# A change to a kernel

A Trainium2 kernel in raw Bass. Each change is traced through the code before it is run; then its result is given, and at the end why.

## The inputs

The reference program's inputs, by name, type and shape:

~~~text
x: float32 [4, 512, 512]
ctx_2048: float32 [4, 512, 512]
L0_ffn_Wr: float32 [512, 8]
L0_ffn_Wg: float32 [8, 512, 512]
L0_ffn_Wu: float32 [8, 512, 512]
L0_ffn_Wd: float32 [8, 512, 512]
~~~

## The kernel

This version passes the check below. Parts that the changes do not touch are left out, as marked.

~~~python
from contextlib import ExitStack
import concourse.bass as bass
from concourse import mybir
F32 = mybir.dt.float32
F32R = mybir.dt.float32r
BF16 = mybir.dt.bfloat16
I32 = mybir.dt.int32
U32 = mybir.dt.uint32
ALU = mybir.AluOpType
ACT = mybir.ActivationFunctionType
AX_X = mybir.AxisListType.X
ds = bass.ds
P = 128
B, S, D = 4, 512, 512
E, F, TOPK = 8, 512, 2
KC = D // P
TB = S // P
NT = B * TB
HB = TB // 2
LN_EPS = 1e-5
FP8_MAX, ACT_EPS, W_EPS = 448.0, 1e-4, 1e-6
CAP = B * S + P
ZROW = E * CAP
NTILE = (TOPK * B * S + E * (P - 1)) // P
NFULL = TOPK * B * S // P
FLIGHT = 8
T_PAR, T_WREADY, T_ROW, T_PAD, T_FREE, T_LAST, T_LOW, T_TILES, T_END = 0, 40, 80, 120, 128, 136, 138, 139, 140
EXP_MASK = 0x7F800000
MIN_NORMAL = 2.0 ** -6
ROUND_AT = 1.5 * 2.0 ** 20
class Chain:
    def __init__(self, eng, sem, per, i, before=0):
        self.eng, self.sem, self.per, self.start, self.n = eng, sem, per, before + i * per, 0
    def add(self, ins):
        ins.then_inc(self.sem, 1)
        self.n += 1
    def sync(self):
        self.eng.wait_ge(self.sem, self.start + self.n)
    def sync_alone(self, wait_alone):
        wait_alone(self.eng, self.sem, self.start + self.n)
    def link(self, ins):
        self.add(ins)
        self.sync()
    def close(self):
        assert self.n == self.per, (self.n, self.per)
def xattn_moe(nc, x, ctx_in, Wr, Wg, Wu, Wd, out):
    with ExitStack() as ctx:
        def sb(name, shape, dt):
            return ctx.enter_context(nc.sbuf_tensor(name, shape, dt))
        def sem(name):
            return ctx.enter_context(nc.semaphore(name))
        x1 = sb("x1", [P, NT, D], F32)
        wsplit = sb("wsplit", [P, 2, 3, 2, KC, F], F32R)
        wraw = sb("wraw", [P, 2, KC, F], F32)
# ... lines 55 to 64 left out
        before = sb("before", [P, P], BF16)
        ones = sb("ones", [P, P], BF16)
        iot = sb("iot", [P, 64], I32)
        alti = sb("alti", [P, E], I32)
        io = sb("io", [P, 64], F32)
        alt = sb("alt", [P, E], F32)
# ... lines 71 to 74 left out
        stats = sb("stats", [P, 2, TB, 6], F32)
        mv = sb("mv", [P, 2, TB, 2], F32)
        sd = sb("sd", [P, 2, TB], F32)
        rstd = sb("rstd", [P, 2, TB], F32)
        nmr = sb("nmr", [P, 2, TB], F32)
        NB = TB * KC
        xmax = sb("xmax", [P, NB], F32)
        xsc = sb("xsc", [P, NB], F32)
        xinv = sb("xinv", [P, NB], F32)
        cmaxp = sb("cmaxp", [P, NB], F32)
        cmax = sb("cmax", [P, NB], F32)
        csc = sb("csc", [P, NB], F32)
        cinv = sb("cinv", [P, NB], F32)
        rl = sb("rl", [P, TB, E], F32)
        rl2 = sb("rl2", [P, TB, E], F32)
        eq = sb("eq", [P, TB, E], F32)
        top = sb("top", [P, 2, TB], F32)
        pick = sb("pick", [P, 2, TB], F32)
        oh = sb("oh", [P, 2, TB, E], F32)
        selb = sb("selb", [P, TB, E], BF16)
        cum = sb("cum", [P, TB + 1, E], BF16)
        place = sb("place", [P, TB, E], F32)
        slot = sb("slot", [P, TB, 2], F32)
        slot_i = sb("slot_i", [P, TB, 2], I32)
        oh_all = sb("oh_all", [P, 2, NT, E], F32)
        slot_all = sb("slot_all", [P, NT, 2], F32)
        lg_all = sb("lg_all", [P, NT, E], F32)
        m_all = sb("m_all", [P, NT], F32)
        yrow_i = sb("yrow_i", [P, NT, 2], I32)
        wmix = sb("wmix", [P, 2, NT], F32)
        count = sb("count", [P, 4, E], F32)
        tabf = sb("tabf", [P, T_END], F32)
        tab = sb("tab", [P, T_END], I32)
        small = sb("small", [P, 6, NT], F32)
        cT = wsplit[:, 1, 0, :, :, :]
        y2 = (y2_even, wraw[:, 1, :, :])
        rows, hid = magx[:, 0, :], magx[:, 1, :]
        sg, yt = magc[:, 0, :], magc[:, 1, :]
        rT, hT = xT[:, 0, :, :, :], xT[:, 1, :, :, :]
        zero = xq[:, 0, :]
        blank = wsplit[:, 0, 2, 1, 0, :].bitcast(F32)
        fetch_buf = (wraw[:, :, :, :].rearrange("p s k f -> p (s k) f"), cxq)
        spare = ctxq[:, :, :].rearrange("p t d -> p (t d)")
        le = spare[:, 0:NTILE * E].rearrange("p (t e) -> p t e", e=E)
        le2 = spare[:, 512:512 + NTILE * E].rearrange("p (t e) -> p t e", e=E)
        over = spare[:, 1024:1024 + E * NT].rearrange("p (e j) -> p e j", j=NT)
        expo = spare[:, 1152:1152 + NT * E].rearrange("p (t e) -> p t e", e=E)
        expo2 = spare[:, 1280:1280 + NT * E].rearrange("p (t e) -> p t e", e=E)
        ohm = spare[:, 1408:1408 + 2 * NT * E].rearrange("p (a e) -> p a e", e=E)
        ps = [ctx.enter_context(nc.psum_tensor(f"ps{i}", [P, 512], F32)) for i in range(8)]
        ps_T, ps_at, ps_small = ps[0:4], ps[4:6], ps[7]
        ps_g, ps_u, ps_y, ps_hT, ps_rT = ps[0], ps[1], ps[4], ps[5], ps[2]
        def logits_needed(b, lo):
            return b + 1 + (lo > 0)
        def turned_in(j):
            return (ps[6], ps_at[0], ps[6], ps_T[3])[j]
        def choice_bank(b, lo):
            return ps_small if b + 1 < B else ps_T[1 + lo // HB]
        grouped = nc.dram_tensor("grouped", [ZROW + P, D], F32, kind="Internal").ap()
        results = nc.dram_tensor("results", [NTILE * P, D], F32, kind="Internal").ap()
        x_rows = x.rearrange("b s d -> (b s) d")
        out_rows = out.rearrange("b s d -> (b s) d")
        weights = (Wg, Wu, Wd)
        x_loaded, ctx_loaded, wr_loaded = sem("x_loaded"), sem("ctx_loaded"), sem("wr_loaded")
        masks_ready, consts_ready, pool_set = sem("masks_ready"), sem("consts_ready"), sem("pool_set")
        dve_const = sem("dve_const")
        ctx_maxed, ctx_max_all, ctx_scaled = sem("ctx_maxed"), sem("ctx_max_all"), sem("ctx_scaled")
        x_scaled, ctx_quant, x_quant = sem("x_scaled"), sem("ctx_quant"), sem("x_quant")
        ln1_var, ln1_sd, ln1_ready, ln1_done = sem("ln1_var"), sem("ln1_sd"), sem("ln1_ready"), sem("ln1_done")
        ctx_magnified, ctx_biased, ctx_rounded, ctx_ready = sem("ctx_magnified"), sem("ctx_biased"), sem("ctx_rounded"), sem("ctx_ready")
        x_biased, x_rounded, xq_ready = sem("x_biased"), sem("x_rounded"), sem("xq_ready")
        cT_formed, cT_high, cT_low = sem("cT_formed"), sem("cT_high"), sem("cT_low")
        xT_formed, xT_high, xT_low = sem("xT_formed"), sem("xT_high"), sem("xT_low")
        attn_done, x1_ready, x1_stats = sem("attn_done"), sem("x1_ready"), sem("x1_stats")
        ln2_var, ln2_sd, ln2_ready, y2_ready = sem("ln2_var"), sem("ln2_sd"), sem("ln2_ready"), sem("y2_ready")
        yT_formed, yT_ready, logits_done = sem("yT_formed"), sem("yT_ready"), sem("logits_done")
        chosen, ranks_done, slots_ready = sem("chosen"), sem("ranks_done"), sem("slots_ready")
        scattered = sem("scattered")
        w_loaded = [sem("w_loaded0"), sem("w_loaded1")]
        w_split, w_ready = sem("w_split"), sem("w_ready")
        counts_done, pads_ready = sem("counts_done"), sem("pads_ready")
        table_ready, zero_ready = sem("table_ready"), sem("zero_ready")
        padded, rows_loaded = sem("padded"), sem("rows_loaded")
        rT_formed, rT_high, rT_low = sem("rT_formed"), sem("rT_high"), sem("rT_low")
        up_done, silu_done, hid_ready = sem("up_done"), sem("silu_done"), sem("hid_ready")
        hT_formed, hT_high, hT_low = sem("hT_formed"), sem("hT_high"), sem("hT_low")
        tiles_done, yt_ready, yt_stored = sem("tiles_done"), sem("yt_ready"), sem("yt_stored")
        exp_in, exp_done, mix_ready = sem("exp_in"), sem("exp_done"), sem("mix_ready")
        fetched_low = sem("fetched_low")
        fetched_high = [sem(f"fetched_high{s}") for s in range(FLIGHT)]
        low_mixed, row_ready, out_stored = sem("low_mixed"), sem("row_ready"), sem("out_stored")
        blank_ready, results_cleared = sem("blank_ready"), sem("results_cleared")
        waited = sem("waited")
        dve_l, dve_q, dve_a = sem("dve_l"), sem("dve_q"), sem("dve_a")
        dve_r, dve_t, dve_m = sem("dve_r"), sem("dve_t"), sem("dve_m")
        def wait_alone(eng, sem_, value):
            eng.wait_ge(sem_, value)
            eng.sem_inc(waited, 1)
        def table_value(eng, column, low, high=NTILE):
            return eng.value_load(tab[0:1, column:column + 1], min_val=low, max_val=high)
        def pad_expert(eng, e):
            pad = eng.value_load(tab[0:1, T_PAD + e:T_PAD + e + 1], min_val=0, max_val=ZROW - P)
            eng.dma_start(grouped[ds(pad, P), :], zero).then_inc(padded, 16)
        block = ctx.enter_context(nc.Block())
        @block.sync
        def _(sp):
            def load_x(b):
                sp.dma_start(x1[:, TB * b:TB * b + TB, :],
                             x_rows[S * b:S * b + S, :].rearrange("(t p) d -> p t d", p=P)).then_inc(x_loaded, 16)
            def load_ctx(b):
                sp.dma_start(ctxq[:, :, :], ctx_in[b].rearrange("(t p) d -> p t d", p=P)).then_inc(ctx_loaded, 16)
            load_ctx(0)
            load_x(0)
            sp.dma_start(wr[:, :, :], Wr.rearrange("(k p) e -> p k e", p=P)).then_inc(wr_loaded, 16)
            for b in range(1, B):
                sp.wait_ge(x_loaded, 16 * b)
                load_x(b)
            for b in range(1, B):
                sp.wait_ge(cT_formed, TB * b)
                load_ctx(b)
                sp.wait_ge(blank_ready, 1)
                part = NTILE // (B - 1)
                sp.dma_start(results[(b - 1) * part * P:b * part * P, :].rearrange("(t p) d -> p t d", p=P),
                             blank.unsqueeze(1).broadcast_to([P, part, D])).then_inc(results_cleared, 16)
            sp.wait_ge(zero_ready, 1)
            sp.dma_start(grouped[ZROW:ZROW + P, :], zero).then_inc(padded, 16)
            sp.wait_ge(pads_ready, 1)
            for e in range(E // 2):
                pad_expert(sp, e)
            sp.wait_ge(padded, 16 * (E + 1))
            sp.wait_ge(table_ready, 1)
            sp.wait_ge(scattered, 16 * 2 * NT)
            def load_rows(t):
                row = sp.value_load(tab[0:1, ds(T_ROW + t, 1)], min_val=0, max_val=ZROW)
                sp.dma_start(rows, grouped[ds(row, P), :]).then_inc(rows_loaded, 16)
            def store_result(t):
                sp.wait_ge(yt_ready, t + 1)
                sp.dma_start(results[ds(t * P, P), :], yt).then_inc(yt_stored, 16)
            load_rows(0)
            sp.wait_ge(rT_formed, 1)
            load_rows(1)
            sp.wait_ge(rT_formed, 2)
            load_rows(2)
            sp.wait_ge(results_cleared, 16 * (B - 1))
            def rows_and_result(t):
                sp.wait_ge(rT_formed, t + 2)
                load_rows(t + 2)
                store_result(t - 1)
            tiles_ = table_value(sp, T_TILES, NFULL)
            with sp.Fori(1, NFULL - 1) as t:
                rows_and_result(t)
            with sp.Fori(NFULL - 1, NTILE - 1) as t:
                with sp.If(t + 1 < tiles_):
                    rows_and_result(t)
            store_result(table_value(sp, T_LAST, NFULL - 2, NTILE - 2))
            store_result(table_value(sp, T_LAST + 1, NFULL - 1, NTILE - 1))
            with sp.Fori(0, NT) as i:
                sp.wait_ge(row_ready, i + 1)
                sp.dma_start(out_rows[ds(i * P, P), :],
                             x1[:, ds(i, 1), :].rearrange("p a d -> p (a d)")).then_inc(out_stored, 16)
            sp.wait_ge(out_stored, 16 * NT)
        @block.gpsimd
        def _(pool):
# ... lines 238 to 241 left out
            nc.gpsimd.iota(alti[:, :], pattern=[[0, E // 2], [-2, 2]], base=1, channel_multiplier=0).then_inc(pool_set, 1)
            pool.wait_ge(pool_set, 5)
            nc.gpsimd.affine_select(out=ident[:, :], in_=ident[:, :], compare_op=ALU.not_equal, fill=1.0,
                                    base=0, pattern=[[-1, P]], channel_multiplier=1).then_inc(masks_ready, 1)
            nc.gpsimd.affine_select(out=before[:, :], in_=before[:, :], compare_op=ALU.is_gt, fill=0.0,
                                    base=0, pattern=[[1, P]], channel_multiplier=-1).then_inc(masks_ready, 1)
            def load_weights(e, m, stage):
                src = weights[m][ds(e, 1)].rearrange("a (k p) f -> p (a k) f", p=P)
                pool.dma_start(wraw[:, stage, :, :], src).then_inc(w_loaded[stage], 16)
            def split_weights(m, slot_, stage, nth, count_before, last):
                wait_alone(pool, w_loaded[stage], 16 * (nth + 1))
                high, low = wsplit[:, slot_, m, 0, :, :], wsplit[:, slot_, m, 1, :, :]
                nc.gpsimd.tensor_scalar(high, wraw[:, stage, :, :], 1.0, 1.0, ALU.mult, ALU.mult).then_inc(w_split, 1)
                pool.wait_ge(w_split, count_before + 1)
                nc.gpsimd.tensor_tensor(low, wraw[:, stage, :, :], high.bitcast(F32),
                                        ALU.subtract).then_inc(w_split if last is None else w_ready, 1)
                if last is None:
                    wait_alone(pool, w_split, count_before + 2)
                else:
                    wait_alone(pool, w_ready, last)
            def ctx_max(b):
                pool.wait_ge(ctx_maxed, b + 1)
                nc.gpsimd.partition_all_reduce(cmax[:, :], cmaxp[:, :], P,
                                               bass.bass_isa.ReduceOp.max).then_inc(ctx_max_all, 1)
            def round_off(b, j, buf, mag, biased, rounded):
                pool.wait_ge(biased, TB * b + j + 1)
                nc.gpsimd.tensor_tensor(buf[:, j, :], buf[:, j, :], mag[:, j % 2, :], ALU.subtract).then_inc(rounded, 1)
            def ctx_bias(b, j):
                pool.wait_ge(ctx_magnified, TB * (b - 1) + j + 1)
                nc.gpsimd.tensor_tensor(ctxq[:, j, :], ctxq[:, j, :], magc[:, j % 2, :], ALU.add).then_inc(ctx_biased, 1)
            def quantisation(b):
                ctx_max(b)
                for j in range(TB):
                    if b > 0:
                        ctx_bias(b, j)
                    round_off(b, j, ctxq, magc, ctx_biased, ctx_rounded)
                for j in range(TB):
                    round_off(b, j, xq, magx, x_biased, x_rounded)
            def scatter(b, lo=0, n=TB):
                pool.wait_ge(slots_ready, b + 1 + (lo > 0))
                for j in range(lo, lo + n):
                    for c in range(2):
                        nc.gpsimd.indirect_dma_start(
                            grouped[:, :], bass.IndirectOffsetOnAxis(ap=slot_i[:, j, c:c + 1], axis=0),
                            y2[b % 2][:, j, :], None).then_inc(scattered, 16)
            load_weights(0, 0, 0)
            quantisation(0)
            split_weights(0, 0, 0, 0, 0, None)
            load_weights(0, 1, 0)
            quantisation(1)
            split_weights(1, 0, 0, 1, 2, None)
            load_weights(0, 2, 0)
            quantisation(2)
            scatter(0)
            quantisation(3)
            scatter(1)
            pool.wait_ge(results_cleared, 16 * (B - 1))
            split_weights(2, 0, 0, 2, 4, 1)
            load_weights(1, 0, 0)
            scatter(2)
            scatter(3, 0, HB)
            scatter(3, HB, HB)
            pool.wait_ge(attn_done, NT)
            split_weights(0, 1, 0, 3, 5, None)
            pool.wait_ge(rows_loaded, 32)
            load_weights(1, 2, 0)
            pool.wait_ge(scattered, 32 * NT)
            load_weights(1, 1, 1)
            split_weights(1, 1, 1, 0, 7, None)
            load_weights(2, 0, 1)
            split_weights(2, 1, 0, 4, 9, 2)
            load_weights(2, 1, 0)
            pool.wait_ge(table_ready, 1)
            def expert(e, slot_, nth0, nth1, before_, first_stage, load_next):
                free = pool.value_load(tab[0:1, ds(T_FREE + e - 2, 1)], min_val=1, max_val=NTILE + 1)
                wait_alone(pool, tiles_done, free)
                a, z = first_stage, 1 - first_stage
                n = [nth0, nth1]
                split_weights(0, slot_, a, n[a], before_, None)
                load_weights(e, 2, a)
                split_weights(1, slot_, z, n[z], before_ + 2, None)
                if load_next:
                    load_weights(e + 1, 0, z)
                split_weights(2, slot_, a, n[a] + 1, before_ + 4, e + 1)
                if load_next:
                    load_weights(e + 1, 1, a)
            with pool.Fori(0, E // 2 - 2) as q:
                expert(2 + 2 * q, 0, 5 + 3 * q, 1 + 3 * q, 10 + 10 * q, 1, True)
                expert(3 + 2 * q, 1, 6 + 3 * q, 3 + 3 * q, 15 + 10 * q, 0, True)
            expert(E - 2, 0, 11, 7, 30, 1, True)
            expert(E - 1, 1, 12, 9, 35, 0, False)
            def fetch(i, which, fetched):
                nc.gpsimd.indirect_dma_start(
                    fetch_buf[i // FLIGHT][:, i % FLIGHT, :], None, results[:, :],
                    bass.IndirectOffsetOnAxis(ap=yrow_i[:, i, which:which + 1], axis=0)).then_inc(fetched, 16)
            pool.wait_ge(mix_ready, 1)
            wait_alone(pool, yt_stored, table_value(pool, T_LOW, NFULL // 2) * 16)
            for i in range(NT):
                fetch(i, 0, fetched_low)
            wait_alone(pool, yt_stored, table_value(pool, T_TILES, NFULL) * 16)
            for i in range(NT):
                pool.wait_ge(low_mixed, i + 1)
                if i >= FLIGHT:
                    pool.wait_ge(row_ready, i - FLIGHT + 1)
                fetch(i, 1, fetched_high[i % FLIGHT])
        @block.scalar
        def _(act):
            def ln1_deviation(b):
                act.wait_ge(ln1_var, b + 1)
                nc.scalar.activation(sd[:, 0, :], mv[:, 0, :, 1], ACT.Sqrt, bias=eps[:, :]).then_inc(ln1_sd, 1)
            def normalise(which, x_tile, j, out_, done):
                nc.scalar.activation(out_[:, j, :], x1[:, x_tile, :], ACT.Identity, bias=nmr[:, which, j:j + 1],
                                     scale=rstd[:, which, j:j + 1]).then_inc(done, 1)
            def ln1(b):
                act.wait_ge(ln1_ready, b + 1)
                if b > 0:
                    act.wait_ge(xT_formed, TB * b)
                for j in range(TB):
                    normalise(0, TB * b + j, j, xq, ln1_done)
            def ln2(b, half):
                act.wait_ge(ln2_ready, 2 * b + half + 1)
                if b >= 2 and half == 0:
                    act.wait_ge(scattered, 32 * TB * (b - 1))
                for j in range(HB * half, HB * half + HB):
                    normalise(1, TB * b + j, j, y2[b % 2], y2_ready)
            def ln2_deviation(b, half):
                act.wait_ge(ln2_var, 2 * b + half + 1)
                nc.scalar.activation(sd[:, 1, HB * half:HB * half + HB], mv[:, 1, HB * half:HB * half + HB, 1],
                                     ACT.Sqrt, bias=eps[:, :]).then_inc(ln2_sd, 1)
            def scale_blocks(b, j, buf, factors, before_, count_before_, after_):
                act.wait_ge(before_, count_before_)
                for k in range(KC):
                    v = buf[:, j, k * P:(k + 1) * P]
                    last = nc.scalar.activation(v, v, ACT.Copy, scale=factors[:, KC * j + k:KC * j + k + 1])
                last.then_inc(after_, 1)
            def quantise_ctx(b, j):
                scale_blocks(b, j, ctxq, cinv, ctx_scaled, b + 1, ctx_quant)
            def quantise_x(b, j):
                scale_blocks(b, j, xq, xinv, x_scaled, b + 1, x_quant)
            def dequantise_ctx(b, j):
                scale_blocks(b, j, ctxq, csc, ctx_rounded, TB * b + j + 1, ctx_ready)
            def dequantise_x(b, j):
                scale_blocks(b, j, xq, xsc, x_rounded, TB * b + j + 1, xq_ready)
            def high_ctx(b):
                for k in range(KC):
                    act.wait_ge(cT_formed, KC * b + k + 1)
                    nc.scalar.activation(cT[:, 0, k, :], ps_T[k][:, :], ACT.Copy).then_inc(cT_high, 1)
            def high_x(b, j):
                act.wait_ge(xT_formed, TB * b + j + 1)
                nc.scalar.activation(xT[:, j, 0, :, :], ps_T[j][:, :].rearrange("p (k c) -> p k c", c=P),
                                     ACT.Copy).then_inc(xT_high, 1)
            def transposed_y2(b, j):
                act.wait_ge(yT_formed, TB * b + j + 1)
                nc.scalar.activation(y2T[:, j % 2, :, :], turned_in(j)[:, :].rearrange("p (k c) -> p k c", c=P),
                                     ACT.Copy).then_inc(yT_ready, 1)
            act.wait_ge(consts_ready, 1)
            nc.scalar.activation(table_pull[:, :], eps[:, :], ACT.Sqrt)
            ln1_deviation(0)
# ... lines 400 to 461 left out
            for j in range(HB, TB):
                transposed_y2(B - 1, j)
            act.wait_ge(pads_ready, 1)
            for e in range(E // 2, E):
                pad_expert(act, e)
            act.wait_ge(exp_in, 1)
            nc.scalar.activation(expo2, expo, ACT.Exp).then_inc(exp_done, 1)
            def high_rows(t):
                act.wait_ge(rT_formed, t + 1)
                nc.scalar.activation(rT[:, 0, :, :], ps_rT[:, :].rearrange("p (k c) -> p k c", c=P),
                                     ACT.Copy).then_inc(rT_high, 1)
            def silu(t):
                act.wait_ge(up_done, 2 * t + 1)
                nc.scalar.activation(sg, ps_g[:, :], ACT.Silu).then_inc(silu_done, 1)
            def high_hid(t):
                act.wait_ge(hT_formed, t + 1)
                nc.scalar.activation(hT[:, 0, :, :], ps_hT[:, :].rearrange("p (k c) -> p k c", c=P),
                                     ACT.Copy).then_inc(hT_high, 1)
            def result(t, first=False):
                act.wait_ge(tiles_done, t + 2)
                if not first:
                    act.wait_ge(yt_stored, 16 * t)
                nc.scalar.activation(yt, ps_y[:, :], ACT.Copy).then_inc(yt_ready, 1)
            high_rows(0)
# ... lines 486 to 492 left out
            def tile(t):
                act.wait_ge(hid_ready, t)
                silu(t)
                high_rows(t + 1)
                result(t - 1)
                high_hid(t)
            tiles_ = table_value(act, T_TILES, NFULL)
            with act.Fori(2, NFULL) as t:
                tile(t)
            with act.Fori(NFULL, NTILE) as t:
                with act.If(t < tiles_):
                    tile(t)
            result(table_value(act, T_LAST + 1, NFULL - 1, NTILE - 1))
        @block.vector
        def _(dve):
            V = nc.vector
# ... lines 509 to 515 left out
            c.add(V.tensor_scalar(rev[:, :], io[:, 0:E], -1.0, float(E), ALU.mult, ALU.add))
            c.add(V.tensor_scalar(cape[:, :], io[:, 0:E], float(CAP), None, ALU.mult))
            c.add(V.memset(small[:, 0, :], 0.0))
            c.close()
            c.sync()
            V.memset(small[:, 1, :], 0.0).then_inc(consts_ready, 1)
            V.memset(blank, 0.0).then_inc(blank_ready, 1)
            def tiles(ap, n=TB):
                return ap.unsqueeze(2).broadcast_to([P, n, E])
            def experts(ap, n=TB):
                return ap.unsqueeze(1).broadcast_to([P, n, E])
            def block_max(out_, buf):
                return V.tensor_reduce(out_[:, :], buf[:, :, :].rearrange("p t (k c) -> p (t k) c", c=P), AX_X, ALU.max,
                                       apply_absolute_value=True)
            def ln_aggregate(c, which, lo, n, var_ready):
                for j in range(lo, lo + n):
                    last = V.bn_aggr(mv[:, which, j, :], stats[:, which, j, :])
                    if j < lo + n - 1:
                        c.add(last)
                last.then_inc(var_ready, 1)
            def ln_scale(c, which, lo, n, ready):
                r_ = rstd[:, which, lo:lo + n]
                c.link(V.reciprocal(r_, sd[:, which, lo:lo + n]))
                V.scalar_tensor_tensor(nmr[:, which, lo:lo + n], mv[:, which, lo:lo + n, 0], -1.0, r_,
                                       ALU.mult, ALU.mult).then_inc(ready, 1)
            def ln2_aggregate(c, b, half):
                dve.wait_ge(x1_stats, TB * b + HB * half + HB)
                ln_aggregate(c, 1, HB * half, HB, ln2_var)
            def ln1_scale(c, b):
                dve.wait_ge(ln1_sd, b + 1)
                ln_scale(c, 0, 0, TB, ln1_ready)
                c.close()
            def ln2_scale(c, b, half):
                dve.wait_ge(ln2_sd, 2 * b + half + 1)
                ln_scale(c, 1, HB * half, HB, ln2_ready)
            def scales(c, maxima, scale, inv, floor, ready):
                c.link(V.tensor_scalar(maxima[:, :], maxima[:, :], floor, None, ALU.max))
                c.add(V.tensor_scalar(scale[:, :], maxima[:, :], 1.0 / FP8_MAX, None, ALU.mult))
                c.link(V.reciprocal(inv[:, :], maxima[:, :]))
                V.tensor_scalar(inv[:, :], inv[:, :], FP8_MAX, None, ALU.mult).then_inc(ready, 1)
            def ln1_stats(c, b):
                dve.wait_ge(x_loaded, 16 * (b + 1))
                for j in range(TB):
                    c.add(V.bn_stats(stats[:, 0, j, :], x1[:, TB * b + j, :]))
                c.sync()
                ln_aggregate(c, 0, 0, TB, ln1_var)
            def ctx_maxima(b):
                dve.wait_ge(ctx_loaded, 16 * (b + 1))
                block_max(cmaxp, ctxq).then_inc(ctx_maxed, 1)
            def x_maxima(c, b):
                dve.wait_ge(ln1_done, TB * (b + 1))
                c.link(block_max(xmax, xq))
            def ctx_scales(c, b):
                dve.wait_ge(ctx_max_all, b + 1)
                scales(c, cmax, csc, cinv, W_EPS, ctx_scaled)
            def to_grid(c, b, j, buf, mag, quantised, rounded, biased):
                v, m = buf[:, j, :], mag[:, j % 2, :]
                dve.wait_ge(quantised, TB * b + j + 1)
                if TB * b + j >= 2:
                    dve.wait_ge(rounded, TB * b + j - 1)
                c.link(V.tensor_scalar(m.bitcast(U32), v.bitcast(U32), EXP_MASK, None, ALU.bitwise_and))
                c.link(V.tensor_scalar(m, m, MIN_NORMAL, ROUND_AT, ALU.max, ALU.mult))
                V.tensor_tensor(v, v, m, ALU.add).then_inc(biased, 1)
            def ctx_magnitude(c, b, j):
                dve.wait_ge(ctx_quant, TB * b + j + 1)
                dve.wait_ge(ctx_rounded, TB * b + j - 1)
                m = magc[:, j % 2, :]
                c.link(V.tensor_scalar(m.bitcast(U32), ctxq[:, j, :].bitcast(U32), EXP_MASK, None, ALU.bitwise_and))
                V.tensor_scalar(m, m, MIN_NORMAL, ROUND_AT, ALU.max, ALU.mult).then_inc(ctx_magnified, 1)
            def ctx_to_grid(c, b, j):
                to_grid(c, b, j, ctxq, magc, ctx_quant, ctx_rounded, ctx_biased)
            def x_to_grid(c, b, j):
                to_grid(c, b, j, xq, magx, x_quant, x_rounded, x_biased)
            NL1, NL2, NQ0, NQ = TB + 3 + 1, 2 + 2, 1 + 3 + 3 + 2 * 2 * TB, 1 + 3 + 3 + 3 * TB
            def low_ctx(b):
                for k in range(KC):
                    dve.wait_ge(cT_high, KC * b + k + 1)
                    V.tensor_tensor(cT[:, 1, k, :], ps_T[k][:, :], cT[:, 0, k, :].bitcast(F32),
                                    ALU.subtract).then_inc(cT_low, 1)
            def low_x(b, j):
                dve.wait_ge(xT_high, TB * b + j + 1)
                V.tensor_tensor(xT[:, j, 1, :, :], ps_T[j][:, :].rearrange("p (k c) -> p k c", c=P),
                                xT[:, j, 0, :, :].bitcast(F32), ALU.subtract).then_inc(xT_low, 1)
            def add_attention(b, j):
                dve.wait_ge(attn_done, TB * b + j + 1)
                V.tensor_tensor(x1[:, TB * b + j, :], ps_at[j % 2][:, :], x1[:, TB * b + j, :],
                                ALU.add).then_inc(x1_ready, 1)
                dve.wait_ge(x1_ready, TB * b + j + 1)
                V.bn_stats(stats[:, 1, j, :], x1[:, TB * b + j, :]).then_inc(x1_stats, 1)
            NR, NR_LAST = 27, 25 + 24
            def choose(r, b, lo, n):
                w = slice(lo, lo + n)
                if lo == 0:
                    r.add(V.tensor_copy(cum[:, 0, :], cum[:, TB, :]))
                dve.wait_ge(logits_done, logits_needed(b, lo))
                r.link(V.tensor_copy(rl[:, w, :], choice_bank(b, lo)[:, lo * E:(lo + n) * E].rearrange("p (t e) -> p t e", e=E)))
                src = rl
                for c in range(2):
                    r.link(V.tensor_reduce(top[:, c, w], src[:, w, :], AX_X, ALU.max))
                    r.link(V.tensor_tensor(eq[:, w, :], src[:, w, :], tiles(top[:, c, w], n), ALU.is_equal))
                    r.link(V.tensor_tensor(eq[:, w, :], eq[:, w, :], experts(rev[:, :], n), ALU.mult))
                    r.link(V.tensor_reduce(pick[:, c, w], eq[:, w, :], AX_X, ALU.max))
                    r.link(V.tensor_tensor(oh[:, c, w, :], experts(rev[:, :], n), tiles(pick[:, c, w], n), ALU.is_equal))
                    if c == 0:
                        r.link(V.scalar_tensor_tensor(rl2[:, w, :], oh[:, 0, w, :], -3.0e38, rl[:, w, :], ALU.mult, ALU.add))
                        src = rl2
                r.link(V.tensor_tensor(selb[:, w, :], oh[:, 0, w, :], oh[:, 1, w, :], ALU.add))
                for j in range(lo, lo + n):
                    last = V.tensor_tensor(cum[:, j + 1, :], cum[:, j, :], selb[:, j, :], ALU.add)
                    if j < lo + n - 1:
                        r.link(last)
                last.then_inc(chosen, 1)
            def give_slots(r, b, lo, n):
                w, wb = slice(lo, lo + n), slice(TB * b + lo, TB * b + lo + n)
                for c in range(2):
                    r.add(V.tensor_copy(oh_all[:, c, wb, :], oh[:, c, w, :]))
                r.add(V.tensor_copy(lg_all[:, wb, :], rl[:, w, :]))
                r.add(V.tensor_copy(m_all[:, wb], top[:, 0, w]))
                dve.wait_ge(ranks_done, b + 1 + (lo > 0))
                r.link(V.tensor_tensor(place[:, w, :], choice_bank(b, lo)[:, (TB + lo) * E:(TB + lo + n) * E].rearrange(
                    "p (t e) -> p t e", e=E), experts(cape[:, :], n), ALU.add))
                for c in range(2):
                    r.link(V.tensor_tensor(eq[:, w, :], oh[:, c, w, :], place[:, w, :], ALU.mult))
                    r.link(V.tensor_reduce(slot[:, w, c], eq[:, w, :], AX_X, ALU.add))
                r.add(V.tensor_copy(slot_all[:, wb, :], slot[:, w, :]))
                if b > 0:
                    dve.wait_ge(scattered, 32 * TB * b)
                V.tensor_copy(slot_i[:, w, :], slot[:, w, :]).then_inc(slots_ready, 1)
            def first_layernorm(b):
                c = Chain(dve, dve_l, NL1, b)
                ln1_stats(c, b)
                return c
            ctx_maxima(0)
            first = first_layernorm(0)
            c = Chain(dve, dve_q, NQ0, 0)
            ctx_scales(c, 0)
            ln1_scale(first, 0)
            ctx_to_grid(c, 0, 0)
            first = first_layernorm(1)
            ctx_to_grid(c, 0, 1)
            x_maxima(c, 0)
            scales(c, xmax, xsc, xinv, ACT_EPS, x_scaled)
            ctx_to_grid(c, 0, 2)
            ctx_to_grid(c, 0, 3)
            ln1_scale(first, 1)
            for j in range(TB):
                x_to_grid(c, 0, j)
            c.close()
            low_ctx(0)
            low_x(0, 0)
            low_x(0, 1)
            second = None
            for b in range(B):
                if b + 2 < B:
                    first = first_layernorm(b + 2)
                if b >= 1:
                    ln2_scale(second, b - 1, 1)
                    second.close()
                    r = Chain(dve, dve_r, NR, b - 1)
                low_x(b, 2)
                low_x(b, 3)
                second = Chain(dve, dve_a, NL2, b)
                if b + 1 < B:
                    c = Chain(dve, dve_q, NQ, b, NQ0)
                    ctx_maxima(b + 1)
                    x_maxima(c, b + 1)
                    ctx_scales(c, b + 1)
                    scales(c, xmax, xsc, xinv, ACT_EPS, x_scaled)
                    ctx_magnitude(c, b + 1, 0)
                    ctx_magnitude(c, b + 1, 1)
                if b + 2 < B:
                    ln1_scale(first, b + 2)
                for j in range(HB):
                    if j == 1 and b >= 1 and b + 1 < B:
                        choose(r, b - 1, 0, TB)
                    if b + 1 < B:
                        ctx_magnitude(c, b + 1, HB + j)
                    add_attention(b, j)
                    if b + 1 < B:
                        x_to_grid(c, b + 1, j)
                ln2_aggregate(second, b, 0)
                for j in range(HB, TB):
                    add_attention(b, j)
                    if b + 1 < B:
                        x_to_grid(c, b + 1, j)
                    if j == HB:
                        ln2_scale(second, b, 0)
                        if b + 1 == B:
                            choose(r, b - 1, 0, TB)
                ln2_aggregate(second, b, 1)
                if b >= 1 and b + 1 < B:
                    give_slots(r, b - 1, 0, TB)
                    r.close()
                if b + 1 < B:
                    c.close()
                    low_ctx(b + 1)
                    low_x(b + 1, 0)
                    low_x(b + 1, 1)
            ln2_scale(second, B - 1, 1)
            second.close()
            give_slots(r, B - 2, 0, TB)
            r.close()
            V.memset(zero, 0.0).then_inc(zero_ready, 1)
            r = Chain(dve, dve_r, NR_LAST, 0, NR * (B - 1))
            choose(r, B - 1, 0, HB)
            give_slots(r, B - 1, 0, HB)
            choose(r, B - 1, HB, HB)
            n_rows, n_tiles, upto, base = (count[:, i, :] for i in range(4))
            t = Chain(dve, dve_t, 33, 0)
            dve.wait_ge(counts_done, 1)
            t.link(V.tensor_copy(n_rows, ps_small[:, 0:E]))
            t.link(V.tensor_tensor(tabf[:, T_PAD:T_PAD + E], n_rows, cape[:, :], ALU.add))
            V.tensor_copy(tab[:, T_PAD:T_PAD + E], tabf[:, T_PAD:T_PAD + E]).then_inc(pads_ready, 1)
            give_slots(r, B - 1, HB, HB)
            r.close()
            t.link(V.tensor_scalar(tabf[:, 0:NT], io[:, 0:NT], float(P), None, ALU.mult))
            t.link(V.tensor_tensor(over, n_rows.unsqueeze(2).broadcast_to([P, E, NT]),
                                   tabf[:, 0:NT].unsqueeze(1).broadcast_to([P, E, NT]), ALU.is_gt))
            t.link(V.tensor_reduce(n_tiles, over, AX_X, ALU.add))
            t.link(V.tensor_copy(upto[:, 0:1], n_tiles[:, 0:1]))
            for e in range(1, E):
                t.link(V.tensor_tensor(upto[:, e:e + 1], upto[:, e - 1:e], n_tiles[:, e:e + 1], ALU.add))
            tcol = io[:, 0:NTILE].unsqueeze(2).broadcast_to([P, NTILE, E])
            t.link(V.tensor_tensor(le, tcol, experts(upto, NTILE), ALU.is_ge))
            t.link(V.tensor_tensor(le2, le, experts(alt[:, :], NTILE), ALU.mult))
# ... lines 741 to 745 left out
            t.link(V.tensor_tensor(rowc, io[:, 0:NTILE], rowc, ALU.subtract))
            t.link(V.tensor_scalar(rowc, rowc, float(P), None, ALU.mult))
            t.link(V.scalar_tensor_tensor(rowc, tabf[:, T_WREADY:T_WREADY + NTILE], float(CAP), rowc, ALU.mult, ALU.add))
            t.link(V.tensor_scalar(tabf[:, T_WREADY:T_WREADY + NTILE], tabf[:, T_WREADY:T_WREADY + NTILE], 1.0, None, ALU.add))
            idle = le[:, :, E - 1]
            t.link(V.tensor_scalar(le2[:, :, 0], rowc, -1.0, float(ZROW), ALU.mult, ALU.add))
            t.link(V.tensor_tensor(le2[:, :, 0], le2[:, :, 0], idle, ALU.mult))
            t.link(V.tensor_tensor(rowc, rowc, le2[:, :, 0], ALU.add))
            t.link(V.tensor_scalar(tabf[:, T_FREE:T_FREE + E], upto, 1.0, None, ALU.add))
            t.link(V.tensor_tensor(tabf[:, T_LAST:T_LAST + 2], upto[:, E - 1:E].broadcast_to([P, 2]), rev[:, E - 2:E],
                                   ALU.subtract))
# ... lines 757 to 760 left out
            t.link(V.tensor_tensor(base, upto, n_tiles, ALU.subtract))
            t.close()
            m = Chain(dve, dve_m, 22, 0)
            m.link(V.scalar_tensor_tensor(base, base, float(P), cape[:, :], ALU.mult, ALU.subtract))
            m.link(V.tensor_tensor(ohm, oh_all[:, :, :, :].rearrange("p a t e -> p (a t) e"), experts(base, 2 * NT), ALU.mult))
            m.link(V.tensor_reduce(small[:, 0:2, :].rearrange("p a t -> p (a t)"), ohm, AX_X, ALU.add))
            m.link(V.tensor_tensor(slot_all[:, :, :], slot_all[:, :, :], small[:, 0:2, :].rearrange("p a t -> p t a"), ALU.add))
# ... lines 768 to 771 left out
            m.link(V.tensor_copy(yrow_i[:, :, :], small[:, 0:2, :].rearrange("p a t -> p t a")))
            V.tensor_tensor(expo, lg_all[:, :, :], m_all[:, :].unsqueeze(2).broadcast_to([P, NT, E]),
                            ALU.subtract).then_inc(exp_in, 1)
            dve.wait_ge(exp_done, 1)
            m.link(V.tensor_reduce(small[:, 2, :], expo2, AX_X, ALU.add))
            m.link(V.reciprocal(small[:, 2, :], small[:, 2, :]))
            m.link(V.tensor_tensor(expo2, expo2, small[:, 2, :].unsqueeze(2).broadcast_to([P, NT, E]), ALU.mult))
            for n in range(2):
                m.link(V.tensor_tensor(expo, expo2, oh_all[:, n, :, :], ALU.mult))
                m.link(V.tensor_reduce(wmix[:, n, :], expo, AX_X, ALU.add))
            m.link(V.tensor_tensor(small[:, 3, :], wmix[:, 0, :], wmix[:, 1, :], ALU.add))
            m.link(V.reciprocal(small[:, 3, :], small[:, 3, :]))
            m.link(V.tensor_tensor(wmix[:, :, :], wmix[:, :, :], small[:, 3, :].unsqueeze(1).broadcast_to([P, 2, NT]),
                                   ALU.mult))
            m.link(V.tensor_scalar(small[:, 5, :], first_low, -1.0, 1.0, ALU.mult, ALU.add))
# ... lines 787 to 789 left out
            V.tensor_tensor(wmix[:, 1, :], small[:, 2, :], small[:, 3, :], ALU.add).then_inc(mix_ready, 1)
            m.close()
            def low_rows(t):
                dve.wait_ge(rT_high, t + 1)
                V.tensor_tensor(rT[:, 1, :, :], ps_rT[:, :].rearrange("p (k c) -> p k c", c=P),
                                rT[:, 0, :, :].bitcast(F32), ALU.subtract).then_inc(rT_low, 1)
            def gate(t):
                dve.wait_ge(up_done, 2 * t + 2)
                dve.wait_ge(silu_done, t + 1)
                V.tensor_tensor(hid, ps_u[:, :], sg, ALU.mult).then_inc(hid_ready, 1)
            def low_hid(t):
                dve.wait_ge(hT_high, t + 1)
                V.tensor_tensor(hT[:, 1, :, :], ps_hT[:, :].rearrange("p (k c) -> p k c", c=P),
                                hT[:, 0, :, :].bitcast(F32), ALU.subtract).then_inc(hT_low, 1)
# ... lines 804 to 807 left out
            def tile(t):
                gate(t)
                low_rows(t + 1)
                low_hid(t)
# ... lines 812 to 817 left out
            def mix(buf, i, s, which, done):
                xi = x1[:, ds(i, 1), :].rearrange("p a d -> p (a d)")
                V.scalar_tensor_tensor(xi, buf[:, ds(s, 1), :].rearrange("p a d -> p (a d)"), wmix[:, which, ds(i, 1)],
                                       xi, ALU.mult, ALU.add).then_inc(done, 1)
            dve.wait_ge(mix_ready, 1)
            dve.wait_ge(fetched_low, 16 * NT)
            for g, buf in enumerate(fetch_buf):
                with dve.Fori(0, FLIGHT) as s:
                    mix(buf, s + g * FLIGHT, s, 0, low_mixed)
            dve.wait_ge(low_mixed, NT)
            for g, buf in enumerate(fetch_buf):
                for s in range(FLIGHT):
# ... lines 830 to 832 left out
        def _(pe):
            def turn_ctx(b):
                for k in range(KC):
                    pe.wait_ge(ctx_ready, TB * (b + 1))
                    if b > 0:
                        pe.wait_ge(xT_low, TB * b)
                    for j in range(TB):
                        last = nc.tensor.transpose(ps_T[k][:, j * P:(j + 1) * P], ctxq[:, j, k * P:(k + 1) * P],
                                                   ident[:, :])
                    last.then_inc(cT_formed, 1)
            def turn_x(b, j):
                pe.wait_ge(xq_ready, TB * b + j + 1)
                pe.wait_ge(cT_low, KC * b + j + 1)
                for k in range(KC):
                    last = nc.tensor.transpose(ps_T[j][:, k * P:(k + 1) * P], xq[:, j, k * P:(k + 1) * P],
                                               ident[:, :])
                last.then_inc(xT_formed, 1)
            def attention(b, j):
                if TB * b + j >= 2:
                    pe.wait_ge(x1_ready, TB * b + j - 1)
                pe.wait_ge(xT_low, TB * b + j + 1)
                n = 0
                for k in range(KC):
                    for xp, cp in ((0, 0), (0, 1), (1, 0)):
                        last = nc.tensor.matmul(ps_at[j % 2][:, :], xT[:, j, xp, k, :], cT[:, cp, k, :],
                                                start=(n == 0), stop=(n == 3 * KC - 1))
                        n += 1
                last.then_inc(attn_done, 1)
            def router(b, half):
                first, second_ = HB * half, HB * half + 1
                for j in (first, second_):
                    pe.wait_ge(y2_ready, TB * b + j + 1)
                    for k in range(KC):
                        last = nc.tensor.transpose(turned_in(j)[:, k * P:(k + 1) * P], y2[b % 2][:, j, k * P:(k + 1) * P],
                                                   ident[:, :])
                    last.then_inc(yT_formed, 1)
                for j in (first, second_):
                    pe.wait_ge(yT_ready, TB * b + j + 1)
                    for k in range(KC):
                        last = nc.tensor.matmul(choice_bank(b, HB * half)[:, j * E:(j + 1) * E], y2T[:, j % 2, k, :], wr[:, k, :],
                                                start=(k == 0), stop=(k == KC - 1))
                if half == 1 or b + 1 == B:
                    last.then_inc(logits_done, 1)
            def ranks(b, lo, n):
                pe.wait_ge(chosen, b + 1 + (lo > 0))
                to = choice_bank(b, lo)[:, (TB + lo) * E:(TB + lo + n) * E]
                nc.tensor.matmul(to, before[:, :], selb[:, lo:lo + n, :].rearrange("p t e -> p (t e)"),
                                 start=True, stop=False)
                nc.tensor.matmul(to, ones[:, :], cum[:, lo:lo + n, :].rearrange("p t e -> p (t e)"),
                                 start=False, stop=True).then_inc(ranks_done, 1)
            pe.wait_ge(masks_ready, 2)
            pe.wait_ge(wr_loaded, 16)
            turn_ctx(0)
            for j in range(TB):
                turn_x(0, j)
            for b in range(B):
                attention(b, 0)
                attention(b, 1)
                if b >= 1:
                    pe.wait_ge(xT_low, TB * (b + 1))
                    router(b - 1, 1)
                attention(b, 2)
                attention(b, 3)
                if b >= 1:
                    ranks(b - 1, 0, TB)
                if b + 1 < B:
                    turn_ctx(b + 1)
                    for j in range(TB - 1):
                        turn_x(b + 1, j)
                    if b >= 1:
                        pe.wait_ge(slots_ready, b)
                pe.wait_ge(x1_ready, TB * b + 3)
                router(b, 0)
                if b + 1 < B:
                    turn_x(b + 1, TB - 1)
            router(B - 1, 1)
            ranks(B - 1, 0, HB)
            pe.wait_ge(chosen, B + 1)
            nc.tensor.matmul(ps_small[:, 0:E], ones[:, :], cum[:, TB, :], start=True, stop=True).then_inc(counts_done, 1)
            ranks(B - 1, HB, HB)
            def turn_rows(t):
                pe.wait_ge(rows_loaded, 16 * (t + 1))
                for k in range(KC):
                    last = nc.tensor.transpose(ps_rT[:, k * P:(k + 1) * P], rows[:, k * P:(k + 1) * P], ident[:, :])
                return last
            def expert_of(t):
                return pe.value_load(tab[0:1, ds(T_PAR + t, 1)], min_val=0, max_val=1)
# ... lines 920 to 932 left out
            def down(t, first=False):
                slot_ = expert_of(t)
                pe.wait_ge(hT_low, t + 1)
                if not first:
                    pe.wait_ge(yt_ready, t)
                n = 0
                for k in range(KC):
                    for hp, wp in ((0, 0), (0, 1), (1, 0)):
                        last = nc.tensor.matmul(ps_y[:, :], hT[:, hp, k, :], wsplit[:, ds(slot_, 1), 2, wp, k, :],
                                                start=(n == 0), stop=(n == 3 * KC - 1))
                        n += 1
                last.then_inc(tiles_done, 1)
            def turn_hid(t):
                pe.wait_ge(hid_ready, t + 1)
                for k in range(KC):
                    last = nc.tensor.transpose(ps_hT[:, k * P:(k + 1) * P], hid[:, k * P:(k + 1) * P], ident[:, :])
                last.then_inc(hT_formed, 1)
# ... lines 950 to 960 left out
            def tile(t):
                gate_up(t)
                turn_rows(t + 1).then_inc(rT_formed, 1)
                down(t - 1)
                turn_hid(t)
# ... lines 966 to 972 left out
_INS = ['x', 'ctx_2048', 'L0_ffn_Wr', 'L0_ffn_Wg', 'L0_ffn_Wu', 'L0_ffn_Wd']
_OUTS = [((4, 512, 512), 'float32')]
def kernel(**inputs):
# ... lines 976 to 981 left out
    for name in _INS:
        a = _np.ascontiguousarray(inputs[name])
        arrays[f"in_{name}_dram"] = a
        args.append(nc.dram_tensor(f"in_{name}_dram", a.shape, _mybir.dt.from_np(a.dtype), kind="ExternalInput").ap())
    for i, (shape, dtype) in enumerate(_OUTS):
        dt = _mybir.dt.from_np(_np.dtype(dtype))
        args.append(nc.dram_tensor(f"out_{i}_dram", shape, dt, kind="ExternalOutput").ap())
# ... lines 989 to 992 left out
~~~

## The check

Each version is built for the chip and then run in the instruction-level simulator with its race detector on. The run must end, and the outputs must be finite and agree with the reference within bounds. A version can fail by a data race, a semaphore race, a deadlock, NaN or inf, wrong values, a read of memory that it has not written, or a refusal by the build. The simulator fills memory that was never written with NaN and refuses most reads of bytes that still belong to an earlier tile.

## Change 1, to the kernel above

~~~diff
--- before.py
+++ after.py
@@ -95,7 +95,7 @@
         cum = sb("cum", [P, TB + 1, E], BF16)
         place = sb("place", [P, TB, E], F32)
         slot = sb("slot", [P, TB, 2], F32)
-        slot_i = sb("slot_i", [P, TB, 2], I32)
+        slot_i = sb("slot_i", [P, 2, TB, 2], I32)
         oh_all = sb("oh_all", [P, 2, NT, E], F32)
         slot_all = sb("slot_all", [P, NT, 2], F32)
         lg_all = sb("lg_all", [P, NT, E], F32)
@@ -282,7 +282,7 @@
                 for j in range(lo, lo + n):
                     for c in range(2):
                         nc.gpsimd.indirect_dma_start(
-                            grouped[:, :], bass.IndirectOffsetOnAxis(ap=slot_i[:, j, c:c + 1], axis=0),
+                            grouped[:, :], bass.IndirectOffsetOnAxis(ap=slot_i[:, b % 2, j, c:c + 1], axis=0),
                             y2[b % 2][:, j, :], None).then_inc(scattered, 16)
             load_weights(0, 0, 0)
             quantisation(0)
@@ -638,9 +638,9 @@
                     r.link(V.tensor_tensor(eq[:, w, :], oh[:, c, w, :], place[:, w, :], ALU.mult))
                     r.link(V.tensor_reduce(slot[:, w, c], eq[:, w, :], AX_X, ALU.add))
                 r.add(V.tensor_copy(slot_all[:, wb, :], slot[:, w, :]))
-                if b > 0:
-                    dve.wait_ge(scattered, 32 * TB * b)
-                V.tensor_copy(slot_i[:, w, :], slot[:, w, :]).then_inc(slots_ready, 1)
+                if b >= 2:
+                    dve.wait_ge(scattered, 32 * TB * (b - 1))
+                V.tensor_copy(slot_i[:, b % 2, w, :], slot[:, w, :]).then_inc(slots_ready, 1)
             def first_layernorm(b):
                 c = Chain(dve, dve_l, NL1, b)
                 ln1_stats(c, b)
@@ -694,14 +694,19 @@
                     if b + 1 < B:
                         x_to_grid(c, b + 1, j)
                 ln2_aggregate(second, b, 0)
+                if b + 1 == B:
+                    ln2_scale(second, b, 0)
+                    choose(r, b - 1, 0, TB)
                 for j in range(HB, TB):
                     add_attention(b, j)
                     if b + 1 < B:
                         x_to_grid(c, b + 1, j)
                     if j == HB:
-                        ln2_scale(second, b, 0)
-                        if b + 1 == B:
-                            choose(r, b - 1, 0, TB)
+                        if b + 1 < B:
+                            ln2_scale(second, b, 0)
+                        else:
+                            give_slots(r, b - 1, 0, TB)
+                            r.close()
                 ln2_aggregate(second, b, 1)
                 if b >= 1 and b + 1 < B:
                     give_slots(r, b - 1, 0, TB)
@@ -713,8 +718,6 @@
                     low_x(b + 1, 1)
             ln2_scale(second, B - 1, 1)
             second.close()
-            give_slots(r, B - 2, 0, TB)
-            r.close()
             V.memset(zero, 0.0).then_inc(zero_ready, 1)
             r = Chain(dve, dve_r, NR_LAST, 0, NR * (B - 1))
             choose(r, B - 1, 0, HB)
@@ -892,8 +895,10 @@
                     pe.wait_ge(xT_low, TB * (b + 1))
                     router(b - 1, 1)
                 attention(b, 2)
+                if b + 1 == B:
+                    ranks(b - 1, 0, TB)
                 attention(b, 3)
-                if b >= 1:
+                if b >= 1 and b + 1 < B:
                     ranks(b - 1, 0, TB)
                 if b + 1 < B:
                     turn_ctx(b + 1)
~~~

### Trace

1. The diff, hunk by hunk.
 - `slot_i` grows from `[P, TB, 2]` to `[P, 2, TB, 2]` I32, 32 bytes to 64 per partition.
 - `scatter` reads its offsets from `slot_i[:, b % 2, j, c:c + 1]`.
 - `give_slots` writes `slot_i[:, b % 2, w, :]`. Its wait on `scattered` changes from `32 * TB * b` for b > 0 to `32 * TB * (b - 1)` for b >= 2.
 - In the vector loop at b = 3, `ln2_scale(second, 3, 0)` and `choose(r, 2, 0, TB)` move ahead of `add_attention(3, 2)`. `give_slots(r, 2, 0, TB)` and `r.close()` come directly after it.
 - The old `give_slots(r, B - 2, ...)` after the loop goes.
 - On the PE, `ranks(2, 0, TB)` moves between `attention(3, 2)` and `attention(3, 3)`.

2. Shapes. The offset slice is `[P, 1]` as before, and the copy into `slot_i[:, b % 2, w, :]` is `[P, n, 2]` on both sides. Every half is written by `give_slots(b)` before `slots_ready` releases `scatter(b)`: b = 0, 2 in half 0 and b = 1, 3 in half 1. Growth is 32 bytes, so no space sum is needed.

3. Could the PE and the vector queue block each other at b = 3? The PE runs attention(3,0), attention(3,1), router(2,1), attention(3,2), ranks(2), attention(3,3). Vector runs add(3,0), add(3,1), aggregate, ln2_scale(3,0), choose(2), add(3,2), give_slots(2), add(3,3).
 - attention(3,2) needs `x1_ready` 13, which comes from add(3,0).
 - choose(2) needs `logits_done` 3: router(0,1), router(1,1), router(2,1). The third precedes attention(3,2) on the PE.
 - ranks(2) needs `chosen` 3, from choose(2). add(3,2) needs `attn_done` 15, issued before ranks(2).
 - give_slots(2) needs `ranks_done` 3, after attention(3,2). attention(3,3) needs `x1_ready` 14, which is past. add(3,3) needs `attn_done` 16.
 The printed waits form no cycle. ACT's order for `ln2_deviation(3, 0)` is left out; its own wait `ln2_var` >= 7 comes from the aggregate, which still precedes.

4. PSUM. ranks(2) writes `ps_small` columns 32 to 63, after `chosen` 3, and so after choose(2) has read columns 0 to 31 of that bank. give_slots(2) reads it after `ranks_done` 3. The next write there is the counts matmul, behind `chosen` 5, which follows give_slots(2) in the vector stream with its links waited for. attention(3,3) writes `ps[5]`, another bank. router(3,0) writes `ps[6]`, `ps_at[0]` (after `x1_ready` 15) and `ps_T[1]`. No collision comes from the move.

5. Chains. `second` per b: two aggregates add 1 each and two scales link 1 each, total 4 = `NL2`, in the same order as before. `r` for b = 2 holds the same choose plus give_slots instructions, closed once, before `Chain(dve, dve_r, NR_LAST, ...)`. `cum`, `selb`, `rl` and `oh` are overwritten by choose(3,0) only after `ranks_done` 3 was awaited in give_slots(2). This part closes.

6. Now `scattered`. Each `scatter(b)` of TB tiles issues 8 indirect DMAs of 16, so 128: totals 128, 256, 384, 512. Before the change, give_slots(b) waited for 128·b, every increment issued so far, before raising `slots_ready`. So scatter(b) could start only after scatters 0 to b−1 had landed. That made every later partial wait, ACT's `act.wait_ge(scattered, 32 * TB * (b - 1))` in ln2 included, refer to definite DMAs. In give_slots(3, HB) the value 384 had already been awaited by give_slots(3, 0).

7. After the change, by hand:
 - give_slots(0): no wait. scatter(0) issued, 128 pending.
 - give_slots(1): no wait on `scattered`. Its `slots_ready` 2 releases scatter(1), up to 256 issued.
 - give_slots(2): waits for 128, then `slots_ready` 3 releases scatter(2), up to 384 issued.
 - give_slots(3, 0): waits for 256, meant as scatters 0 and 1.

8. Does another wait keep scatter(2) behind the landing of scatter(1)? On Pool, between `scatter(1)` and `scatter(2)` stand `results_cleared`, `w_loaded[0]`, `w_split` and `w_ready`; none counts scatters. `slots_ready` 3 comes from the vector engine, whose give_slots(2) asks only for 128. ACT asks for 256 in `ln2(3, 0)`, but give_slots(2) needs from ACT `ln2_sd` 7, which precedes ln2(3,0), and, among other earlier work, the y2T copies of batch 2 for router(2,1). Nothing printed makes `slots_ready` 3 depend on ACT having passed 256; ACT's lines for that stretch are left out, though its `ln2(3, 0)` has `ln2_ready` 7 as its other condition.

9. So can `scattered >= 256` be met by the wrong increments? scatter(1) and scatter(2) can be in flight together on one semaphore. The Trainium skill's page on DMA says that two DMAs in flight sharing one semaphore let such a wait pass early, because the later one's engine completions fill the count, and that being on the same queue does not order them. Then 256 may be reached with part of scatter(1) outstanding. What it guards is `y2[1]`, overwritten by ln2(3, 0), and `slot_i[:, 1]`, overwritten by give_slots(3, 0), both still sources of scatter(1).

10. The same question for value 128. scatter(1) may be issued while scatter(0) is in flight, since give_slots(1) waits for nothing there. ln2(2, 0) waits for 128 to reuse `y2[0]`. Whether ACT passes that wait before `slots_ready` 2 depends on where it stands relative to `quantise_x(3, 3)`, in lines left out. That instance stays open; the 256 instance does not depend on it.

11. Could the in-order Pool queue excuse it? The kernel's other partial waits have their DMAs serialised: `sp.wait_ge(x_loaded, 16 * b)` stands before each `load_x(b)`, and second fetches use one semaphore per flight slot, `fetched_high[i % FLIGHT]`. The total-count waits `32 * NT` and `16 * 2 * NT` need no such order. In practice Pool has weight splitting between scatters 1 and 2, so values would probably be right in time. A detector that goes by ordering would still see a wait that different increments can satisfy.

12. Weighing. The moved compute closes: no deadlock, bank conflict or shape fault. The lost wait leaves `scattered` with partial waits at 256, and possibly 128, while later scatters may already increment it. The ambiguity of the wait itself is met before any memory overlap on `y2` or `slot_i`, and wrong values are unlikely on ordinary timing. The forecast is a semaphore race; the remaining doubt is whether the detector treats DMAs of one Pool queue as completing in order.

Verdict before the run: it fails with a semaphore race (chance of passing: 24 in 100).

### Result

The version failed with a semaphore race.

~~~text
SemaphoreRace: Pool (I-490) increments semaphore 143:scattered from 128 to 144 and is not ordered after Activation (I-1406)'s wait for it >= 128, which can be met by Pool (I-439) (incremented it to 16), Pool (I-442) (incremented it to 32), Pool (I-445) (incremented it to 48), Pool (I-448) (incremented it to 64), Pool (I-451) (incremented it to 80), Pool (I-454) (incremented it to 96), Pool (I-457) (incremented it to 112), Pool (I-460) (incremented it to 128) and also by Pool (I-442) (incremented it to 32), Pool (I-445) (incremented it to 48), Pool (I-448) (incremented it to 64), Pool (I-451) (incremented it to 80), Pool (I-454) (incremented it to 96), Pool (I-457) (incremented it to 112), Pool (I-460) (incremented it to 128) and this update: on hardware the wait may pass after either.
~~~

## Trying a fix

Step 10 left this instance open: Activation's wait for 128 is `ln2(2, 0)`, and 128 to 144 is the first DMA of `scatter(1)`. Steps 8 and 9 cover 256. One Pool wait at the head of each later `scatter(b)` restores the order for every partial wait.

~~~diff
--- before.py
+++ after.py
@@ -280,4 +280,6 @@
             def scatter(b, lo=0, n=TB):
                 pool.wait_ge(slots_ready, b + 1 + (lo > 0))
+                if b > 0 and lo == 0:
+                    pool.wait_ge(scattered, 32 * TB * b)
                 for j in range(lo, lo + n):
                     for c in range(2):
~~~

Pool now waits for 128, 256 and 384 before scatters 1, 2 and 3, so later increments follow the increments that every partial wait on ACT and vector counts. Pool waits only for DMAs it has already issued, so no cycle arises. Counts, space, both halves of `slot_i` and the moved choice stay as they are. The remaining risk is a second fault hidden behind the first, above all in ACT's left-out order at b = 3. Chance of passing: 85 in 100.

The patched version passed the check.

The run confirms that ordering each batch's scatters behind those of the earlier batches removes the reported race and that no second fault shows; the patched version was not run on a chip. The patch cures the fault but gives up all overlap between scatters of different batches, and its wait for 384 is more than needed: once scatter(2) waits for 256, the increments that both 256 waits count have landed. The moved choice and both halves of `slot_i` stay.

## Why change 1 failed

The deciding rule comes from the Trainium skill's DMA page: when DMAs in flight share a semaphore, the later one's engine completions can fill the count before the earlier one has landed. Before the change, `dve.wait_ge(scattered, 32 * TB * b)` in `give_slots(b)` kept the scatters of each batch behind the landing of those of all earlier batches.

A chip is exposed too: the wait may pass early, and ACT may overwrite `y2[0]` while scatter(0) still reads it. That damage was not run.

The trace in hindsight. Steps 6 and 7 decided it: the wait dropped for b = 1 lets scatter(1) start with scatter(0) outstanding. The printed lines alone did not settle the instance at 128: had ACT passed `ln2(2, 0)`'s wait before `quantise_x(3, 3)`, scatter(0) would have landed before `slots_ready` 2 released scatter(1). The message settles step 10's doubt. Step 7 listed the wait for 128 in `give_slots(2)` without testing it as ambiguous. Step 9 built the finding on 256, which has the same mechanism but is not the value reported. Step 11's doubt is settled as well: when it judges a wait on a semaphore that they share, the checker does not treat the DMAs of one Pool queue as completing in order.

To carry over. When a double-buffering change relaxes a wait on a DMA semaphore, check every partial wait on it, on each engine, for later DMAs that can now be in flight before all the increments it means have landed.
